# A change to a kernel

A Trainium2 kernel in raw Bass. Each change is traced through the code before it is run; then its result is given, and at the end why.

## The inputs

From the reference program:

~~~python
kernel_name = 'mk_seq_preln_d2_jaxref_r8_0fda52'
~~~

The reference program's inputs, by name, type and shape:

~~~text
L0_attn_x: float32 [2, 1024, 128]
L0_attn_norm_attn_w: float32 [128]
L0_attn_Wq: float32 [128, 128]
L0_attn_Wk: float32 [128, 32]
L0_attn_Wv: float32 [128, 32]
L0_attn_Wo: float32 [128, 128]
L0_attn_qn_w: float32 [8]
L0_attn_kn_w: float32 [8]
L0_attn_ssm_norm_w: float32 [128]
L0_attn_Wx: float32 [128, 320]
L0_attn_Wdt: float32 [64, 128]
L0_attn_bdt: float32 [128]
L0_attn_A_log: float32 [128, 128]
L0_attn_Dp: float32 [128]
L0_attn_Wsel: float32 [128, 128]
L0_attn_bsel: float32 [128]
L0_attn_sel_gate: float32 [128]
L0_attn_Wimp: float32 [128, 128]
L0_attn_bimp: float32 [128]
L0_attn_Wg: float32 [128, 128]
L0_attn_bg: float32 [128]
L0_attn_Wout: float32 [128, 128]
L0_attn_norm_ffn_w: float32 [128]
L0_attn_W1: float32 [128, 1024]
L0_attn_W2: float32 [512, 128]
L0_ffn_scores: float32 [512, 8]
L0_ffn_expert_weights: float32 [512, 2]
L0_ffn_expert_indices: int32 [512, 2]
L0_ffn_w1: float32 [8, 128, 512]
L0_ffn_w2: float32 [8, 512, 128]
L0_ffn_bias: float32 [128]
L1_attn_W_dq: float32 [32, 128]
L1_attn_W_uq: float32 [128, 32]
L1_attn_W_dkv: float32 [32, 128]
L1_attn_W_uk: float32 [128, 32]
L1_attn_W_uv: float32 [128, 32]
L1_attn_W_o: float32 [128, 128]
L1_ffn_w_r1: float32 [128, 32]
L1_ffn_b_r1: float32 [32]
L1_ffn_w_r2: float32 [32, 8]
L1_ffn_b_r2: float32 [8]
L1_ffn_w_h1: float32 [128, 32]
L1_ffn_b_h1: float32 [32]
L1_ffn_w_h2: float32 [32, 1]
L1_ffn_b_h2: float32 [1]
L1_ffn_expert_w1: float32 [8, 256, 64]
L1_ffn_expert_b1: float32 [8, 64]
L1_ffn_expert_w2: float32 [8, 64, 384]
L1_ffn_expert_b2: float32 [8, 384]
L1_ffn_w_s1: float32 [256, 64]
L1_ffn_b_s1: float32 [64]
L1_ffn_w_s2: float32 [64, 384]
L1_ffn_b_s2: float32 [384]
L1_ffn_shared_weight: float32 []
L1_ffn_w_f1: float32 [128, 256]
L1_ffn_b_f1: float32 [256]
L1_ffn_w_f2: float32 [256, 128]
L1_ffn_b_f2: float32 [128]
L1_ffn_integration_weight: float32 [128]
L1_ffn_mu: float32 [128]
~~~

## The kernel

This version passes the check below. Parts that the changes do not touch are left out, as marked.

~~~python
import numpy as np
import concourse.bass as bass
from concourse import mybir
from contextlib import ExitStack, contextmanager
F32 = mybir.dt.float32
BF16 = mybir.dt.bfloat16
I32 = mybir.dt.int32
ALU = mybir.AluOpType
ACT = mybir.ActivationFunctionType
AX = mybir.AxisListType
D = 128
BATCH, SEQ = 2, 1024
# ... lines 13 to 18 left out
GROUPS = 4
# ... lines 20 to 48 left out
        self.bank = [pairs[i // 2][:, i % 2, :] for i in range(8)]
# ... lines 50 to 80 left out
    def m(self, name, rows=128, lo=0, n=None):
        o = MOFF[name] + lo
        return self.mats[0:rows, o:o + (MATS[name] - lo if n is None else n)]
    def m_at(self, name, rows, cols=None):
# ... lines 85 to 87 left out
    def c(self, name, rows=128):
# ... lines 89 to 95 left out
        n[0] += 1
        ins.then_inc(sem, 1)
        eng.wait_ge(sem, n[0])
    return link
def blocks(n):
    return range(n // BLK)
def sl(i, w=BLK):
    return slice(i * w, (i + 1) * w)
Q_ORDER = [0, 0, 0, 1, 1, 1, 2, 2, 2]
K_ORDER = [0, 1, 2] * 3
def attention(k, tag, q_lin, k_lin, k_heads, v, causal, attn_t, front, units, tok=None, residual=False,
              probs=()):
    nc = k.nc
    scale = float(HD) ** -0.5
    shared = k_heads == GROUPS
    nk = 1 if shared else 4
    ROWS = 9 * HD
    MROW = ROWS
    KROWS = MROW + 3
    QT = SEQ // TILE
    UNITS = 2 * GROUPS
    CONSTS = 4 if causal else 1
    RING = 3
    COMBINE = 900
    with ExitStack() as ctx:
        qa = [k.sb(f"{tag}_qa{i}", [128, 4, SEQ], BF16, ctx) for i in range(RING)]
        ka = [k.sb(f"{tag}_ka{i}", [128, nk, SEQ], BF16, ctx) for i in range(RING)]
        probs = [*probs, *(k.sb(f"{tag}_probs{i}", [128, 2, BLK], F32, ctx) for i in range(4 - len(probs)))]
        mx = k.sb(f"{tag}_mx", [128, QT, 4], F32, ctx)
        mneg = k.sb(f"{tag}_mneg", [128, QT, 4], F32, ctx)
        mres = k.sb(f"{tag}_mres", [128, QT, 4], F32, ctx)
        mparts = k.sb(f"{tag}_mparts", [128, QT, 3, 4], BF16, ctx)
        mrow = k.sb(f"{tag}_mrow", [12, 2, BLK], BF16, ctx)
        osb = k.sb(f"{tag}_osb", [128, BLK], F32, ctx)
        rden = k.sb(f"{tag}_rden", [128, 4, 4], F32, ctx)
        if tok is None:
            tok = k.sb(f"{tag}_tok", [128, T], F32, ctx)
        attn_tok = tok[:, :].rearrange("p (t m) -> p t m", m=HEADS * HD)
        ident_b = k.sb(f"{tag}_identb", [128, 128], BF16, ctx)
        ones = k.sb(f"{tag}_ones", [3, SEQ], BF16, ctx)
        mask_kq = k.sb(f"{tag}_maskkq", [128, 128], BF16, ctx)
        mask_wide = k.sb(f"{tag}_maskwide", [128, SEQ], BF16, ctx) if causal else None
        scores_max = [p.rearrange("p h t -> p (h t)") for p in k.pair[0:2]]
        scores_exp = [k.bank[4], k.bank[5]]
        out_acc = k.bank[6]
        turned = k.bank[7]
        max_units = []
        for qt in range(QT):
            for j in range(4):
                max_units.append((qt, j, SEQ if not causal else (qt + 1) * TILE))
        exp_units = []
        for qb in range(2):
            for kt in range(QT if not causal else 4 * (qb + 1)):
                c0 = max(0, kt * TILE - qb * BLK) if causal else 0
                for hp in range(2):
                    exp_units.append((qb, kt, hp, c0))
        NM, NE = len(max_units), len(exp_units)
        half_end = [max(s for s, u in enumerate(exp_units) if u[0] == qb) for qb in range(2)]
        MID = half_end[0] + 1
        DUE = MID - 6
        weight = [1.0 if not causal else 0.36 + 0.74 * (BLK - c0) / BLK for _, _, _, c0 in exp_units]
        reached = [sum(weight[0:s]) for s in range(NE + 1)]
        cost = [n + 70 for _, _, n in max_units]
        first_half = sum(1 for u in max_units if u[0] < QT // 2)
        joined = [COMBINE if causal and n in (first_half - 1, NM - 1) else 0 for n in range(NM)]
        whole = sum(cost) + sum(joined)
        own_from = min(n for n in range(NM + 1) if sum(cost[n:]) * reached[NE] <= sum(cost) * reached[DUE + 1])
        stream = [(0, n) for n in range(own_from, NM)] + [(1, n) for n in range(own_from)]
        places, done, spent = [], 0, 0
        for place in range(2 * NE):
            upto = done
            share = reached[place // 2] + weight[place // 2] * (1 + place % 2) / 2
            while upto < NM and spent + cost[stream[upto][1]] / 2 <= whole * share / reached[NE]:
                n = stream[upto][1]
                spent += cost[n] + joined[n]
                upto += 1
            places.append(stream[done:upto])
            done = upto
        assert done == NM
        assert own_from >= first_half
# ... lines 176 to 182 stand in the diff
        ones_in = [k.sem(f"{tag}_ones_in{i}") for i in range(RING)]
        max_scored = k.sem(f"{tag}_max_scored")
        max_taken = k.sem(f"{tag}_max_taken")
        mparts_ready = [k.sem(f"{tag}_mparts_ready{h}") for h in range(2)]
        mturned = [k.sem(f"{tag}_mturned{h}") for h in range(2)]
        mrow_ready = [k.sem(f"{tag}_mrow_ready{h}") for h in range(2)]
        mrow_sent = [k.sem(f"{tag}_mrow_sent{h}") for h in range(2)]
        exp_scored = k.sem(f"{tag}_exp_scored")
        probs_ready = k.sem(f"{tag}_probs_ready")
        pv_done = k.sem(f"{tag}_pv_done")
        osb_ready = k.sem(f"{tag}_osb_ready")
        oturned = k.sem(f"{tag}_oturned")
        normed = k.sem(f"{tag}_normed")
        own_dve = k.sem(f"{tag}_own_dve")
        own_norm = k.sem(f"{tag}_own_norm")
        final_turned = k.sem(f"{tag}_final_turned")
        final_copied = k.sem(f"{tag}_final_copied")
        vst = [k.sb(f"{tag}_vst{i}", [128, QT, nk, 32], F32, ctx) for i in range(2)]
        vst_cleared = k.sem(f"{tag}_vst_cleared")
        vstaged = k.sem(f"{tag}_vstaged")
        first_of = [min(i for i, u in enumerate(units) if u[1] == b) for b in range(2)]
        front.borrow(probs, qa, ka, ident_b, const_ready)
        front.mparts_ready = mparts_ready
        def load_k(eng, i, j):
            g, b = units[i]
            heads = slice(g, g + 1) if shared else slice(4 * g, 4 * g + 4)
            eng.dma_start(ka[i % RING][HD * j:HD * j + HD, :, :], k_lin[K_ORDER[j], :, heads, sl(b, SEQ)])\
                .then_inc(loaded[i % 2], 16)
# ... lines 211 to 216 stand in the diff
                        sp.wait_ge(front.sent[b][p], 32)
                    if i < RING and p == 0:
                        front.before_ring(sp, i)
# ... lines 220 to 233 stand in the diff
                    for p in range(3):
                        load_part(i, p)
                def rows(i, half):
                    sp.wait_ge(mrow_ready[half], i + 1)
                    for p in range(3):
                        sp.dma_start(qa[i % RING][MROW + p:MROW + p + 1, :, sl(half)],
                                     mrow[4 * p:4 * p + 4, half, :]).then_inc(mrow_sent[half], 16)
                front.sync_first(sp, load_part)
                if first_of[1 - units[0][1]] == 1:
                    front.sync_second(sp)
                    load(1)
                    rows(0, 0)
                else:
                    load(1)
                    rows(0, 0)
                    front.sync_second(sp)
# ... lines 250 to 257 stand in the diff
            def _(pool):
                nc.gpsimd.memset(ones[:, :], 1.0).then_inc(ones_set, 1)
                pool.wait_ge(ones_set, 1)
                front.gpsimd_first(pool)
                nc.gpsimd.tensor_copy(ident_b[:, :], k.m("ident")).then_inc(const_ready, 1)
                if causal:
                    nc.gpsimd.tensor_copy(mask_kq[:, :], k.m("mask_kq")).then_inc(const_ready, 1)
                    nc.gpsimd.memset(mask_wide[:, 0:SEQ - TILE], 0.0).then_inc(const_ready, 1)
                    nc.gpsimd.tensor_copy(mask_wide[:, SEQ - TILE:], k.m("mask_qk")).then_inc(const_ready, 1)
                pool.wait_ge(const_ready, CONSTS)
                for i in range(2):
                    nc.gpsimd.memset(vst[i][:, :, :, :], 0.0).then_inc(vst_cleared, 1)
                    pool.wait_ge(vst_cleared, 2 * i + 1)
                    nc.gpsimd.memset(vst[i][:, :, :, HD:HD + 1], 1.0).then_inc(vst_cleared, 1)
                    pool.wait_ge(vst_cleared, 2 * i + 2)
                front.gpsimd_second(pool)
                front.gpsimd_third(pool)
            @block.tensor
            def _(pe):
                def kj(j):
                    return 0 if shared else j
                def quad(out, lhs, rhs, start=True):
                    for t in range(4):
                        last = nc.tensor.matmul(out[sl(t, 32), :], lhs[:, sl(t, 32)], rhs, start=start, stop=True,
                                                skip_group_check=True)
                    return last
                def max_unit(i, n):
                    qt, j, w = max_units[n]
                    if n == 0:
                        pe.wait_ge(loaded[i % 2], 18 * 16 * (i // 2 + 1))
                    pe.wait_ge(max_taken, NM * i + max(n - 1, 0))
                    out = scores_max[n % 2]
                    for lo in range(0, w, BLK):
                        hi = min(lo + BLK, w)
                        ins = quad(out[:, lo:hi], qa[i % RING][0:ROWS, j, sl(qt, TILE)],
                                   ka[i % RING][0:ROWS, kj(j), lo:hi])
                    ins.then_inc(max_scored, 1)
# ... lines 295 to 301 stand in the diff
                                                ident_b[:, :], start=True, stop=True)
                    last.then_inc(mturned[half], 1)
                def exp_unit(i, s, halves=(0, 1)):
                    qb, kt, hp, c0 = exp_units[s]
                    if s == 0 and 0 in halves:
                        pe.wait_ge(mrow_sent[0], 48 * (i + 1))
                        if i < RING:
                            pe.wait_ge(ones_in[i], 16)
                    if s == MID and 0 in halves:
                        pe.wait_ge(mrow_sent[1], 48 * (i + 1))
                    for jj in halves:
                        if i > 0 or s > 0:
                            pe.wait_ge(probs_ready, 2 * (NE * i + s) + jj - 1)
                        j = 2 * hp + jj
                        out = scores_exp[jj]
                        diag = causal and kt // 4 == qb
                        ins = quad(out[:, c0:BLK], ka[i % RING][0:KROWS, kj(j), sl(kt, TILE)],
                                   qa[i % RING][0:KROWS, j, qb * BLK + c0:(qb + 1) * BLK])
                        if diag:
                            ins = quad(out[:, c0:c0 + TILE], ident_b[:, :], mask_kq[:, :], start=False)
                        ins.then_inc(exp_scored, 1)
                def pv_quad(i, kt_slot, vstage, part):
                    qb, kt, _, c0 = exp_units[kt_slot]
                    if part == 0:
                        pe.wait_ge(probs_ready, 2 * (NE * i + kt_slot + 2))
                        if kt_slot == 0:
                            pe.wait_ge(vstaged, i + 1)
                        if kt_slot == 0 or kt_slot == MID:
                            pe.wait_ge(osb_ready, 2 * i + qb)
                    mid = (c0 + BLK) // 2
                    cols = slice(c0, mid) if part == 0 else slice(mid, BLK)
                    for j in range(4):
                        last = nc.tensor.matmul(out_acc[32 * j:32 * j + 32, cols], vstage[:, kt, kj(j), :],
                                                probs[(kt_slot + j // 2) % 4][:, j % 2, cols],
                                                start=kt == 0 and part == 0,
                                                stop=kt_slot + 1 == half_end[qb], skip_group_check=True)
                    if part == 1:
                        last.then_inc(pv_done, 2)
                def turn_out(i, qb):
                    pe.wait_ge(osb_ready, 2 * i + qb + 1)
                    pe.wait_ge(normed, 2 * i + qb)
# ... lines 343 to 349 stand in the diff
                def first_pass(i, place):
                    for ahead, n in places[place]:
                        if i + ahead < UNITS:
                            max_unit(i + ahead, n)
                def filler(bank):
                    quad(bank, ident_b[:, :], ident_b[:, :].unsqueeze(1).to_broadcast([128, 4, 128]))
# ... lines 356 to 363 stand in the diff
                        elif odd and i > 0:
                            products_with_v = (i - 1, NE - 2, vst[1 - i % 2])
                        else:
                            products_with_v = None
                        if products_with_v:
                            pv_quad(*products_with_v, 0)
                        exp_unit(i, s, (0,))
                        first_pass(i, 2 * s)
                        exp_unit(i, s, (1,))
                        if s == turn_at[1]:
                            turn_max(i, 1)
                        if s == turn_at[0] and i + 1 < UNITS:
                            turn_max(i + 1, 0)
# ... lines 377 to 383 stand in the diff
                front.tensor_first(pe)
                pe.wait_ge(const_ready, CONSTS)
                for n in range(own_from):
                    max_unit(0, n)
                    front.tensor_second(pe, n)
                    if n >= (own_from - 6 if causal else 8):
                        filler(scores_exp[0][:, :])
                    if n == first_half + 1:
                        turn_max(0, 0)
                for i in range(UNITS):
                    body(i)
                for part in range(2):
                    pv_quad(UNITS - 1, NE - 2, vst[1], part)
                turn_out(UNITS - 1, 1)
                pe.wait_ge(normed, 16)
                for n in range(NBLK):
                    if n >= 2:
                        pe.wait_ge(final_copied, n - 1)
                    for t in range(4):
                        last = nc.tensor.matmul(k.bank[n % 2][:, sl(t, TILE)], attn_tok[:, 4 * n + t, :],
                                                k.m("ident"), start=True, stop=True)
                    last.then_inc(final_turned, 1)
            @block.scalar
            def _(act):
                def rows(i, half):
                    act.wait_ge(mturned[half], i + 1)
                    if i > 0:
                        act.wait_ge(mrow_sent[half], 48 * i)
                    nc.scalar.copy(mrow[:, half, :], turned[0:12, :]).then_inc(mrow_ready[half], 1)
                def out_copy(i, qb):
                    act.wait_ge(pv_done, NE * i + half_end[qb] + 1)
                    act.wait_ge(oturned, 2 * i + qb)
                    nc.scalar.copy(osb[:, :], out_acc[:, :]).then_inc(osb_ready, 1)
                def body(i):
                    for s in range(NE):
                        qb, kt, hp, c0 = exp_units[s]
                        if i > 0 or s >= 4:
                            act.wait_ge(pv_done, NE * i + s - 3)
                        for jj in range(2):
                            act.wait_ge(exp_scored, 2 * (NE * i + s) + jj + 1)
                            nc.scalar.activation(probs[s % 4][:, jj, c0:BLK], scores_exp[jj][:, c0:BLK], ACT.Exp,
                                                 scale=scale).then_inc(probs_ready, 1)
                        if s == 1 and i > 0:
                            out_copy(i - 1, 1)
                        if s == MID + 1:
                            out_copy(i, 0)
                        if s == 3 and i + 1 < UNITS:
                            stage(i + 1)
                        if s == turn_at[1]:
                            rows(i, 1)
                        if s == turn_at[0] and i + 1 < UNITS:
                            rows(i + 1, 0)
                def stage(i):
                    g, b = units[i]
                    if i == 0:
                        act.wait_ge(vst_cleared, 4)
                    if i > 1:
                        act.wait_ge(pv_done, NE * (i - 1))
                    if i == first_of[b]:
                        front.v_wait(act, b)
                    heads = slice(g, g + 1) if shared else slice(4 * g, 4 * g + 4)
                    nc.scalar.copy(vst[i % 2][:, :, :, 0:HD], v[:, b * QT:(b + 1) * QT, heads, :]).then_inc(vstaged, 1)
                front.scalar_first(act)
                front.scalar_second(act)
                stage(0)
                rows(0, 0)
                front.scalar_third(act)
                for i in range(UNITS):
                    body(i)
                out_copy(UNITS - 1, 1)
                for n in range(NBLK if not residual else 0):
                    act.wait_ge(final_turned, n + 1)
                    nc.scalar.copy(attn_t[:, sl(n)], k.bank[n % 2][:, :]).then_inc(final_copied, 1)
            @block.vector
            def _(dve):
                def link(ins, value, sem=own_dve):
                    ins.then_inc(sem, 1)
                    dve.wait_ge(sem, value)
                def take_max(i, n):
                    qt, j, w = max_units[n]
                    dve.wait_ge(max_scored, NM * i + n + 1)
                    out = scores_max[n % 2][:, 0:w]
                    if causal:
                        nc.vector.tensor_tensor_reduce(out, out, mask_wide[:, SEQ - w:SEQ], 1.0, -BIG, ALU.add, ALU.max,
                                                       mx[:, qt, j:j + 1]).then_inc(max_taken, 1)
                    else:
                        nc.vector.reduce_max(mx[:, qt, j:j + 1], out, AX.X).then_inc(max_taken, 1)
                def combine(i, half):
                    base = 8 * i + 4 * half
                    qts = slice(4 * half, 4 * half + 4)
                    mn, mr, mp = mneg[:, qts, :], mres[:, qts, :], mparts[:, qts, :, :]
                    dve.wait_ge(max_taken, NM * i + (first_half if half == 0 else NM))
                    if i > 0:
                        dve.wait_ge(mturned[half], i)
                    link(nc.vector.tensor_scalar_mul(mn, mx[:, qts, :], -1.0), base + 1)
                    link(nc.vector.tensor_copy(mp[:, :, 0, :], mn), base + 2)
                    link(nc.vector.tensor_tensor(mr, mn, mp[:, :, 0, :], ALU.subtract), base + 3)
                    link(nc.vector.tensor_copy(mp[:, :, 1, :], mr), base + 4)
                    nc.vector.tensor_tensor(mp[:, :, 2, :], mr, mp[:, :, 1, :], ALU.subtract)\
                        .then_inc(mparts_ready[half], 1)
                    dve.wait_ge(mparts_ready[half], i + 1)
                def out_norm(i, qb):
                    dve.wait_ge(oturned, 2 * i + qb + 1)
                    dve.wait_ge(normed, 2 * i + qb)
                    tv = turned[:, :].rearrange("p (t j c) -> p t j c", t=4, j=4)
                    link(nc.vector.reciprocal(rden[:, :, :], tv[:, :, :, 8]), 2 * i + qb + 1, own_norm)
                    g, b = units[i]
                    t0 = b * QT + 4 * qb
                    dst = attn_tok[:, t0:t0 + 4, sl(g, 32)].rearrange("p t (j c) -> p t j c", j=4)
                    nc.vector.tensor_tensor(dst, tv[:, :, :, 0:8],
                                            rden[:, :, :].unsqueeze(3).to_broadcast([128, 4, 4, 8]), ALU.mult)\
                        .then_inc(normed, 1)
                def body(i):
                    for s in range(NE):
                        for ahead, n in places[2 * s] + places[2 * s + 1]:
                            if i + ahead < UNITS:
                                take_max(i + ahead, n)
                            if (ahead, n) == (0, NM - 1):
# ... lines 502 to 508 stand in the diff
                front.vector_first(dve)
                dve.wait_ge(const_ready, CONSTS)
                for n in range(own_from):
                    take_max(0, n)
                    front.vector_second(dve, n)
                    if n == first_half - 1:
                        combine(0, 0)
                for i in range(UNITS):
                    body(i)
                out_norm(UNITS - 1, 1)
                for n in range(NBLK if residual else 0):
                    dve.wait_ge(final_turned, n + 1)
                    nc.vector.tensor_tensor(k.x[:, sl(n)], k.x[:, sl(n)], k.bank[n % 2][:, :], ALU.add)\
                        .then_inc(final_copied, 1)
class HybridFront:
    Q_BANK = [0, 2, 1, 3]
    ROT_BANK = [1, 3, 6, 0]
    def __init__(self, k, d, ctx, scan, rall, sqc, v, attn_t):
        self.k, self.d = k, d
        self.scan, self.rall, self.sqc, self.v = scan, rall, sqc, v
        self.wn = k.sb("wn", [128, 192], ctx=ctx)
        self.rotw = k.sb("rotw", [128, 128], ctx=ctx)
        self.rotk = k.sb("rotk", [32, 32], ctx=ctx)
        self.wc = k.sb("wc", [128, 320], ctx=ctx)
        self.wkt = k.sb("wkt", [32, 128], ctx=ctx)
        self.wr = k.sb("wr", [128, 160], ctx=ctx)
        self.tq = scan.bt[:, :].rearrange("p (c t) -> p c t", c=2)
        self.tk = k.sb("rope_k", [128, 2, BLK], ctx=ctx)
        self.sqq = [scan.ct[:, sl(i)] for i in range(2)]
        self.sqk, self.y0 = scan.ct[:, sl(2)], scan.ct[:, sl(3)]
        self.ya = k.sb("norm_step", [128, BLK], ctx=ctx)
        self.rs_tok = k.sb("rs_tok", [128, NT], ctx=ctx)
        self.qparts = [scan.xparts[:, i, :] for i in range(3)]
        self.kparts = [scan.xparts[:, 3, sl(i)] for i in range(3)]
        self.stage = [k.sb(f"made_ahead{i}", [128, SEQ // TILE, TILE], ctx=ctx) for i in range(2)]
        self.q_main = [attn_t[:, sl(b)] for b in blocks(T)]
        self.q_rest = [self.stage[b // 2].rearrange("p t m -> p (t m)")[:, sl(b % 2)] for b in blocks(T)]
        self.k_main, self.k_rest = (k.sb(f"front_work{i}", [128, BLK], ctx=ctx)[:, :] for i in range(2))
        self.tables_in = k.sem("front_tables_in")
        self.scaled = k.sem("front_scaled")
        self.fold_made = k.sem("front_fold_made")
        self.fold_copied = k.sem("front_fold_copied")
        self.kturn_copied = k.sem("front_kturn_copied")
        self.wr_made = k.sem("front_wr_made")
        self.wr_ready = k.sem("front_wr_ready")
        self.stat_c_done = k.sem("front_stat_c_done")
        self.q_made = k.sem("front_q_made")
        self.sqq_ready = k.sem("front_sqq_ready")
        self.k_made = k.sem("front_k_made")
        self.sqk_ready = k.sem("front_sqk_ready")
        self.rot_made = k.sem("front_rot_made")
        self.kr_made = k.sem("front_kr_made")
        self.s_made = k.sem("front_s_made")
        self.y0_ready = k.sem("front_y0_ready")
        self.rall_ready = k.sem("front_rall_ready")
        self.cos_done = k.sem("front_cos_done")
        self.sin_done = k.sem("front_sin_done")
        self.roped = k.sem("front_roped")
        self.spread_made = k.sem("front_spread_made")
        self.unit_ready = k.sem("front_unit_ready")
        self.rest_first = k.sem("front_rest_first")
        self.rest_second = k.sem("front_rest_second")
        self.own_act = k.sem("front_own_act")
        self.own_dve = k.sem("front_own_dve")
        self.v_made = k.sem("front_v_made")
        self.rs_made = k.sem("front_rs_made")
        self.rs_copied = k.sem("front_rs_copied")
        self.v_taken = k.sem("front_v_taken")
        self.made_ahead = k.sem("front_made_ahead")
        self.kept = scan.kept
        self.scan_in = k.sem("front_scan_in")
        self.part_ready = [[k.sem(f"front_part_ready{h}{p}") for p in range(3)] for h in range(2)]
        self.sent = [[k.sem(f"front_sent{h}{p}") for p in range(3)] for h in range(2)]
    def send(self, sp, h, p):
        sp.wait_ge(self.part_ready[h][p], 2)
        sp.dma_start(self.d["q_lin"][p][:, sl(h, SEQ)], self.qparts[p][:, sl(h, SEQ)]).then_inc(self.sent[h][p], 16)
        sp.wait_ge(self.part_ready[h][p], 3)
        lin = self.d["k_lin"][p, 0:32, sl(h, SEQ)].rearrange("c (n t) -> n c t", n=2)
        sp.dma_start(lin, self.kparts[p][sl(h, 64), :]).then_inc(self.sent[h][p], 16)
    def sync_first(self, sp, load_part):
# ... lines 589 to 592 left out
        load_part(0, 0)
        self.send(sp, 0, 2)
        load_part(0, 1)
        load_part(0, 2)
# ... lines 597 to 632 left out
    def before_ring(self, sp, slot):
# ... lines 634 to 664 left out
        bank, wc = k.bank, self.wc
# ... lines 666 to 749 left out
        bank = k.bank
# ... lines 751 to 797 left out
        bank = k.bank
# ... lines 799 to 845 left out
        rows = slice(0, 64)
# ... lines 847 to 918 left out
def prepare(k, d, ctx, x_in, consts_in, rest_in, scan, hc, rall, sqc):
# ... lines 920 to 980 left out
    with nc.Block() as block:
        @block.tensor
        def _(pe):
            def product(what, b):
# ... lines 985 to 992 left out
                elif what == "z":
# ... lines 994 to 996 left out
                elif what == "sel":
                    ins = nc.tensor.matmul(out[:, :], k.m("Wsel"), x, start=True, stop=True)
                elif what == "B":
                    ins = nc.tensor.matmul(out[:, :], k.m("Wx", lo=R_DT, n=N_STATE), x, start=True, stop=True)
                elif what == "C":
                    ins = nc.tensor.matmul(out[:, :], k.m("Wx", lo=R_DT + N_STATE, n=N_STATE), x, start=True, stop=True)
                elif what == "imp":
                    pe.wait_ge(xg_ready, b + 1)
                    ins = nc.tensor.matmul(out[:, :], k.m("Wimp"), xg[:, sl(b)], start=True, stop=True)
                elif what == "g":
                    ins = nc.tensor.matmul(out[:, :], k.m("Wg"), xg[:, sl(b)], start=True, stop=True)
                elif what == "r1":
# ... lines 1009 to 1181 left out
def scan_states(k, ctx, scan, dt_rows, ahead, ssm_in):
# ... lines 1183 to 1219 left out
    UNITS = 16
    STEPS = D // UNITS
# ... lines 1222 to 1231 left out
    with nc.Block() as block:
        @block.sync
        def _(sp):
            def load(b, jj, n):
                row = dt_rows[bass.ds(32 * (n % 4) + 4 * jj + n // 4, 1), b * SEQ:(b + 1) * SEQ]
                u = UNITS * step_of(b, jj) + n
                if n + 2 in AHEAD_UNITS:
                    q = AHEAD_UNITS.index(n + 2)
                    place = NA * step_of(b, jj) + q
                    after(sp, ua_turned, place - 2, place, 3)
                    source = ahead[bass.ds(NA * (jj + STEPS * b) + q, 1)].rearrange("n p t m -> (n p) t m")
                    sp.dma_start(ua[q % 3][:, :, :], source).then_inc(ua_arrived[q % 3], 16)
                after(sp, decay_ready, u - 3, u, 4)
                sp.dma_start(dt[n % 4][:, :], row.to_broadcast([128, SEQ])).then_inc(dt_arrived[n % 4], 16)
            for b in range(2):
                for n in range(UNITS):
                    load(b, 0, n)
                with sp.Fori(1, STEPS) as jj:
                    for n in range(UNITS):
                        load(b, jj, n)
        @block.tensor
        def _(pe):
            def fill(b, jj, n):
                s = step_of(b, jj)
                u = UNITS * s + n
# ... lines 1257 to 1279 left out
            def reduce(b, jj, jp, h):
                s = step_of(b, jj)
                if h == 0:
                    pe.wait_ge(col_ready, 4 * s + jp + 1)
                    pe.wait_ge(hc_ready, UNITS * s + 4 * jp + 4)
# ... lines 1285 to 1299 left out
            def step(b, jj, last):
                first = isinstance(jj, int) and jj == 0
                for n in range(UNITS):
                    if n % 2 == 1:
# ... lines 1304 to 1309 left out
                        elif not first:
                            reduce(b, jj - 1, 3, h)
                        elif b == 1:
# ... lines 1313 to 1315 left out
                    if n + AHEAD < UNITS:
                        fill(b, jj, n + AHEAD)
                    elif not last:
                        fill(b, jj + 1, n + AHEAD - UNITS)
                    elif b == 0:
                        fill(1, 0, n + AHEAD - UNITS)
# ... lines 1322 to 1334 left out
        def _(act):
            nc.scalar.activation(k.warm[:, :], k.m("ident")[0:1, 0:1], ACT.Exp)
            def columns(b, jj):
                s = step_of(b, jj)
                after(act, decay_ready, UNITS * s, s, 1)
# ... lines 1340 to 1345 left out
            def decay(b, jj, n):
                jp, g = n // 4, n % 4
                s = step_of(b, jj)
                u = UNITS * s + n
# ... lines 1350 to 1360 left out
            def step(b, jj):
                columns(b, jj)
                for n in range(UNITS):
# ... lines 1364 to 1371 left out
        def _(dve):
            nc.vector.memset(zero[:, :], 0.0).then_inc(zeroed, 1)
            def unit(b, jj, n):
                s = step_of(b, jj)
                u = UNITS * s + n
# ... lines 1377 to 1383 left out
                elif n in AHEAD_UNITS:
# ... lines 1385 to 1399 left out
            for b in range(2):
                for n in range(UNITS):
# ... lines 1402 to 1404 left out
                with dve.Fori(1, STEPS) as jj:
                    for n in range(UNITS):
# ... lines 1407 to 1409 left out
        def _(pool):
# ... lines 1411 to 1415 left out
            def unit(b, jj, n):
                s = step_of(b, jj)
                u = UNITS * s + n
# ... lines 1419 to 1426 left out
            for b in range(2):
                for n in range(UNITS):
                    unit(b, 0, n)
                with pool.Fori(1, STEPS) as jj:
                    for n in range(UNITS):
                        unit(b, jj, n)
class MiddleFront:
# ... lines 1434 to 1450 left out
        self.rows = k.sb("moe_rows", [3 * EXPERTS, MOE_T], BF16, ctx)
# ... lines 1452 to 1500 left out
    def borrow(self, probs, qa, ka, ident_b, const_ready):
# ... lines 1502 to 1512 left out
        for slot in (2, 1):
            pieces = [t[slot].rearrange("p h t -> p (h t)")[:, sl(i, SEQ)] for t in (qa, ka) for i in range(4)]
# ... lines 1515 to 1522 left out
    def sync_first(self, sp, load_part):
# ... lines 1524 to 1530 left out
        for p in range(3):
            load_part(0, p)
# ... lines 1533 to 1557 left out
    def before_ring(self, sp, slot):
        for p in range(3 if slot else 0):
            sp.wait_ge(self.sent[2 - slot][p], 32)
# ... lines 1561 to 1563 left out
    def group_stats(self, n, members):
        nc, k = self.k.nc, self.k
        for i, slot in enumerate(members):
            last = nc.tensor.matmul(k.bank[n][sl(i, 32), :], k.m("mean128").to_broadcast([128, 32]), self.csq[slot],
# ... lines 1568 to 1571 left out
        rows = sl(i, 32)
# ... lines 1573 to 1583 left out
    def tensor_first(self, pe):
        k, nc = self.k, self.k.nc
        bank, order, NC = k.bank, self.GLU_ORDER, self.CHUNKS
# ... lines 1587 to 1674 left out
        def weights(e):
            if e >= 2:
                pe.wait_ge(self.weighted, 4 * (e - 1))
            elif e == 1:
# ... lines 1679 to 1749 left out
    def scalar_first(self, act):
        k, nc = self.k, self.k.nc
        bank, order, NC = k.bank, self.GLU_ORDER, self.CHUNKS
# ... lines 1753 to 1762 left out
        def centred_square(i, n, slot):
# ... lines 1764 to 1766 left out
            nc.scalar.activation(self.csq[slot], bank[n][:, :], ACT.Square).then_inc(self.csq_ready, 1)
# ... lines 1768 to 1853 left out
    def vector_first(self, dve):
        k, nc = self.k, self.k.nc
        bank, order, NC = k.bank, self.GLU_ORDER, self.CHUNKS
# ... lines 1857 to 1909 left out
        def keep(i, n, slot):
            dve.wait_ge(self.csq_ready, i + 1)
            nc.vector.tensor_copy(self.c_kept[slot], bank[n][:, :]).then_inc(self.c_copied, 1)
# ... lines 1913 to 1919 left out
        def normed(i, n, out, slot, sem):
            dve.wait_ge(self.spread_made, i + 1)
            dve.wait_ge(self.c_copied, max(i + 1, 3))
            nc.vector.tensor_tensor(out, self.c_kept[slot], bank[n][:, :], ALU.mult).then_inc(sem, 1)
        self.keep, self.group_newton, self.normed = keep, group_newton, normed
# ... lines 1925 to 1957 left out
        normed(0, 6, self.hs, 0, self.hs_ready)
        normed(1, 7, k.hn[:, sl(2)], 1, self.hn_ready)
        normed(2, 4, k.hn[:, sl(3)], 2, self.hn_ready)
        add(3)
        for n in range(EXPERTS * NC):
# ... lines 1963 to 1986 left out
            if n == 23:
                normed(3, 7, k.hn[:, sl(1)], 0, self.hn_ready)
# ... lines 1989 to 1992 left out
    def vector_second(self, dve, n):
# ... lines 1994 to 1996 left out
        if n == 14:
            self.normed(4, 6, k.hn[:, sl(0)], 1, self.hn_ready)
# ... lines 1999 to 2009 left out
def refine(k, d, ctx, y):
# ... lines 2011 to 2084 left out
    normed = k.sem("route_normed")
# ... lines 2086 to 2104 left out
    WIDE = 2 * (PAIRS + 1)
    RING = WIDE + 2
    RINGS = RING * (NBLK - 1)
# ... lines 2108 to 2138 left out
    with nc.Block() as block:
        @block.tensor
        def _(pe):
# ... lines 2142 to 2167 left out
            def router():
                for b in range(NBLK):
                    pe.wait_ge(normed, b + 1)
# ... lines 2171 to 2205 left out
            def ring(first, count):
                for n in range(first, first + count):
                    b, r = 1 + n // RING, n % RING
# ... lines 2209 to 2215 left out
            def hidden(u, lo=0, hi=PAIRS + 1):
# ... lines 2217 to 2219 left out
                if u == 0:
                    pe.wait_ge(normed, NBLK)
# ... lines 2222 to 2235 left out
            def control(u, comp, s):
# ... lines 2237 to 2252 left out
                for p in range(PAIRS):
# ... lines 2254 to 2259 left out
                    elif count and p % 2:
# ... lines 2261 to 2329 left out
        def _(act):
# ... lines 2331 to 2349 left out
            def ring(first, count):
                for n in range(first, first + count):
                    b, r = 1 + n // RING, n % RING
# ... lines 2353 to 2452 left out
        def _(dve):
            link = linker(dve, own_dve)
            def normalise():
# ... lines 2456 to 2462 left out
                for b in range(NBLK):
                    dve.wait_ge(norms_spread, b + 1)
                    dve.wait_ge(c_copied, b + 1)
                    nc.vector.tensor_tensor(xi[:, sl(b)], c_kept[b], k.bank[(5, 6, 7, 0)[b]][:, :], ALU.mult)\
                        .then_inc(normed, 1)
# ... lines 2468 to 2513 left out
            def mask(u):
# ... lines 2515 to 2517 left out
                elif u < NBLK:
                    dve.wait_ge(ring_copied, RING * u)
# ... lines 2520 to 2679 left out
def build_program(nc, d, y):
    with ExitStack() as ctx:
        k = Core(nc, ctx)
        scratch = {}
        for name, rows in (("q", HEADS), ("k", HEADS)):
# ... lines 2685 to 2708 left out
        with ExitStack() as layer:
            attn_t = k.sb("attn_t", [128, T], ctx=layer)
            ssm_in = k.sb("ssm_in", [128, T], ctx=layer)
            with ExitStack() as kept:
                scan = ScanInputs(k, kept, ahead_kept)
                with ExitStack() as normed:
                    rall = k.sb("norms", [128, BLK], ctx=normed)
                    sqc = [k.sb(f"centred_squares{i}", [128, 2, BLK], ctx=normed) for i in range(2)]
# ... lines 2717 to 2830 left out
~~~

## The check

Each version is built for the chip and then run in the instruction-level simulator with its race detector on. The run must end, and the outputs must be finite and agree with the reference within bounds. A version can fail by a data race, a semaphore race, a deadlock, NaN or inf, wrong values, a read of memory that it has not written, or a refusal by the build. The simulator fills memory that was never written with NaN and refuses most reads of bytes that still belong to an earlier tile.

## Change 1, to the kernel above

~~~diff
--- before.py
+++ after.py
@@ -176,7 +176,10 @@
         def slot_of(unit):
             return next(p for p in range(2 * NE) if unit in places[p]) // 2
         done_half = [slot_of((1, first_half - 1)), slot_of((0, NM - 1))]
-        turn_at = [done_half[0] + 2, max(done_half[1] + 2, 4)]
+        turn_at = [done_half[0] + 2, done_half[1] + 2]
+        OUT_AT = 5 if causal else 3
+        LOAD_SLOT = [5, 14, 18] if causal else [13, 19, 23]
+        LOAD_SPAN = [6, 4, 4]
         loaded = [k.sem(f"{tag}_loaded{i}") for i in range(2)]
         const_ready = k.sem(f"{tag}_const")
         ones_set = k.sem(f"{tag}_ones_set")
@@ -211,6 +214,10 @@
         with nc.Block() as block:
             @block.sync
             def _(sp):
+                def pace(i, p, n):
+                    if i >= 2:
+                        slot = LOAD_SLOT[p] + n * LOAD_SPAN[p] // 6
+                        sp.wait_ge(exp_scored, 2 * (NE * (i - 2) + slot))
                 def load_part(i, p):
                     g, b = units[i]
                     if i == first_of[b]:
@@ -220,14 +227,17 @@
                         sp.wait_ge(ones_set, 1)
                         sp.dma_start(ka[i][MROW:KROWS, :, :], ones[:, :].unsqueeze(1).to_broadcast([3, nk, SEQ]))\
                             .then_inc(ones_in[i], 16)
-                    elif p == 0:
-                        sp.wait_ge(exp_scored, 2 * NE * (i - RING + 1))
                     if i >= 2 and p == 0:
                         sp.wait_ge(loaded[i % 2], 18 * 16 * (i // 2))
+                    done = 0
                     for j in range(9):
                         if K_ORDER[j] == p:
+                            pace(i, p, done)
+                            done += 1
                             load_k(sp, i, j)
                         if Q_ORDER[j] == p:
+                            pace(i, p, done)
+                            done += 1
                             sp.dma_start(qa[i % RING][HD * j:HD * j + HD, :, :],
                                          q_lin[Q_ORDER[j], :, 4 * g:4 * g + 4, sl(b, SEQ)]).then_inc(loaded[i % 2], 16)
                 def load(i):
@@ -250,8 +260,13 @@
                 for i in range(UNITS):
                     rows(i, 1)
                     if i + 2 < UNITS:
-                        load(i + 2)
-                    if i + 1 < UNITS:
+                        load_part(i + 2, 0)
+                    if causal and i + 1 < UNITS:
+                        rows(i + 1, 0)
+                    if i + 2 < UNITS:
+                        load_part(i + 2, 1)
+                        load_part(i + 2, 2)
+                    if not causal and i + 1 < UNITS:
                         rows(i + 1, 0)
                 front.sync_third(sp)
             @block.gpsimd
@@ -295,7 +310,9 @@
                 def turn_max(i, half):
                     pe.wait_ge(mparts_ready[half], i + 1)
                     if i > 0:
-                        pe.wait_ge(normed, 2 * i - 1 + half)
+                        pe.wait_ge(normed, 2 * i - 1 + (half if not causal else 0))
+                    if causal and half == 1:
+                        pe.wait_ge(mrow_ready[0], i + 1)
                     for t in range(4):
                         last = nc.tensor.matmul(turned[0:12, sl(t, TILE)],
                                                 mparts[:, 4 * half + t, :, :].rearrange("p a j -> p (a j)"),
@@ -343,7 +360,7 @@
                     if qb == 0:
                         pe.wait_ge(mrow_ready[1], i + 1)
                     elif i + 1 < UNITS:
-                        pe.wait_ge(mrow_ready[0], i + 2)
+                        pe.wait_ge(mrow_ready[1 if causal else 0], i + 2)
                     for t in range(4):
                         last = quad(turned[:, sl(t, TILE)], osb[:, sl(t, TILE)], k.m("ident"))
                     last.then_inc(oturned, 1)
@@ -356,8 +373,8 @@
                 def body(i):
                     for s in range(NE):
                         odd = s % 2 == 1
-                        if causal and i == 0 and s in (1, 2, 3, 4, 7, 8, 9, 10):
-                            pe.wait_ge(mrow_ready[0 if s < 7 else 1], 1)
+                        if causal and i == 0 and s in (1, 2, 3, 6, 7, 8, 9, 10):
+                            pe.wait_ge(mrow_ready[0 if s < 6 else 1], 1)
                             filler(turned[:, :])
                         if odd and s > 1:
                             products_with_v = (i, s - 3, vst[i % 2])
@@ -377,7 +394,7 @@
                         first_pass(i, 2 * s + 1)
                         if products_with_v:
                             pv_quad(*products_with_v, 1)
-                        if s == 3 and i > 0:
+                        if s == OUT_AT and i > 0:
                             turn_out(i - 1, 1)
                         if s == MID + 3:
                             turn_out(i, 0)
@@ -502,7 +519,7 @@
                                 combine(i, 1)
                             if (ahead, n) == (1, first_half - 1) and i + 1 < UNITS:
                                 combine(i + 1, 0)
-                        if s == 3 and i > 0:
+                        if s == OUT_AT and i > 0:
                             out_norm(i - 1, 1)
                         if s == MID + 3:
                             out_norm(i, 0)
~~~

### Trace

1. Hunks in order.
- `turn_at[1]` loses its floor of 4; `OUT_AT`, `LOAD_SLOT` and `LOAD_SPAN` are new constants.
- New `pace` on SP waits on `exp_scored`.
- `load_part`: the wait `2 * NE * (i - RING + 1)` goes, and `pace` precedes each of six DMAs into `qa`/`ka`.
- SP main loop: if causal, `rows(i + 1, 0)` moves between parts 0 and 1 of load i+2.
- `turn_max`: if causal, the `normed` count drops for half 1 and a wait on `mrow_ready[0]` is added (bank 7, `turned`).
- `turn_out` with qb 1: if causal, waits on `mrow_ready[1]`.
- Filler slots on `turned` change to 1, 2, 3, 6..10, with the split at 6.
- `turn_out(i-1, 1)` on PE and `out_norm(i-1, 1)` on DVE move from slot 3 to `OUT_AT`.

2. Schedule numbers, causal.
- `exp_units` has 8 + 16 entries, so NE = 24, NM = 32, MID = 8, DUE = 2.
- Costs per qt are 198, 326, ..., 1094, four each: 20672; `whole` = 22472.
- `reached[3]` = 3.115 and `reached[24]` = 21.96, so the tail may cost 20672·3.115/21.96 = 2932. Two units cost 2188 and three cost 3282, so `own_from` = 30.
- The budget is 1023.3 per share. (0,30) needs 547 and place 0 gives 563. (0,31) needs 1641 and place 2 gives 1688, so slot 1. Hence `turn_at[1]` = 3 (it was 4).
- (1,15): 3088 + 5658 + 291 = 9037. Slot 9 ends at 8985 and slot 10 opens at about 9547. Hence `turn_at[0]` = 12.

3. Schedule numbers, not causal. NE = 32, MID = 16, every cost is 1094, `own_from` = 21. (0,31) falls in slot 10 and (1,15) in slot 26, so `turn_at` = [28, 12]. The old floor never bound here, and `OUT_AT` = 3, so this order on `turned` is unchanged.

4. Does the removed wait leave a ring slot open? Load i overwrites the slot of unit i-3, whose last readers end at `exp_scored` = 2·NE·(i-2). `pace` waits for `2 * (NE * (i - 2) + slot)` with slot at least 5 (causal) or 13. For i = 3, causal, that is 58 against the old 48. PE matmuls complete in program order per the Trainium skill's TensorE page, so the earlier max units of that slot are finished too. Every DMA follows a `pace` call, and i = 2 merely gains a wait. The wait is stronger than the one removed.

5. Slots asked for. `K_ORDER` and `Q_ORDER` give three entries each per part, so n is 0..5. Causal: 5..10, then 14,14,15,16,16,17, then 18,18,19,20,20,21. Not causal: 13..18, 19..22 and 23..26 at most. All are below NE. The inner `done` is local to `load_part`, so the outer list counter is untouched.

6. Can SP block PE for ever, causal? Iteration i runs `rows(i,1)`, part 0 of i+2, `rows(i+1,0)`, parts 1 and 2.
- `rows(i,1)` needs ACT's copy at slot 3. PE needs its DMAs only at slot 8, so slots 0..7 run freely.
- Part 0 needs up to 10 exp units; after `rows(i,1)` slots 8 and up are open.
- `rows(i+1,0)` needs ACT at slot 12 of body i, after `turn_max(i+1,0)` in PE slot 12. PE in body i needs load i+1, which iteration i-1 issued in full.
- Parts 1 and 2 need at most 21 units of body i, which need nothing more from SP. Body i+1 slot 0 needs `mrow_sent[0]`, issued already.
- Last trips: i = 6 has no load and issues `rows(7,0)`; i = 7 issues `rows(7,1)` only.
No cycle.

7. Not causal: parts wait to slot 26 of body i, with `rows(i,1)` already sent, since ACT copies it at slot 12 and PE wants it at 16. `rows(i+1,0)` becomes ready at slot 28, after the loads. The queue order is the old one and drains.

8. Bank 7 order, causal body(i): `turn_max(i,1)` at 3, `turn_out(i-1,1)` at 5, `turn_out(i,0)` at 11, `turn_max(i+1,0)` at 12. Each overwrite against the last reader:
- At 3: the previous content is `turn_max(i,0)`, read by ACT `rows(i,0)`. The line `pe.wait_ge(mrow_ready[0], i + 1)` covers it. The earlier `out_norm(i-1,0)` raises `normed` to 2i-1, exactly the count kept.
- At 5, for argument i-1: `mrow_ready[1]` must reach i+1, which is ACT's `rows(i,1)` copy of the slot-3 data.
- At 11: `normed` >= 2i, raised by `out_norm(i-1,1)`.
- At 12: `normed` >= 2(i+1)-1 = 2i+1, raised by `out_norm(i,0)`.
- The final `turn_out(7,1)` skips the row wait, but `normed` >= 15 covers `out_norm(7,0)`.
The PSUM page of the Trainium skill treats any two engines on one bank and quadrant as a collision; these waits order every pair here.

9. Would the old `normed` count have deadlocked? 2i for half 1 needs `out_norm(i-1,1)`, now after slot 3; lowering it to 2i-1 removes that cycle.

10. Waits around slots 3 to 5 for i = 1.
- DVE: slot 1 does `take_max(1,31)` and `combine(1,1)`, needing `mturned[1]` >= 1 from body 0. `mparts_ready[1]` becomes 2, so PE passes.
- ACT: `out_copy(0,1)` at slot 1 needs `pv_done` 24, from `pv_quad(0,22)` in PE slot 1. At slot 3, `stage(2)` needs the same 24, then `rows(1,1)` needs `mturned[1]` >= 2 and `mrow_sent[1]` >= 48; both come.
- PE slot 5: `osb_ready` 2, `normed` 1, `mrow_ready[1]` 2 all arrive. DVE at slot 5 takes places 10 and 11, scored before PE's turn, then waits `oturned` 2.
- ACT slot 4 needs `pv_done` 25, from part 1 of `pv_quad(1,0)` at the end of PE slot 3, which waits on nothing of ACT's slot 4.
- `osb` reuse: `out_copy(i,0)` at slot 9 needs `oturned` 2i, raised at slot 5.
Everything moves.

11. Fillers, i = 0. Slots 1..3 wait for `mrow_ready[0]` 1, so ACT has read the first rows. The slot-3 filler precedes `turn_max(0,1)`. Slots 4 and 5 have none, so the turned rows survive until ACT copies them. Slots 6..10 wait for `mrow_ready[1]` 1, set by ACT at slot 3. Slot 11 then writes `turn_out(0,0)` over junk with start set. `stage(1)` stood before `rows(0, 1)` already.

12. Semaphores. `mrow_sent[0]` cannot mix trips: ACT refuses `rows(i+1,0)` until 48·(i+1) has landed. `loaded[i % 2]` keeps its guard `18 * 16 * (i // 2)`. `own_norm` counts keep their order, since `out_norm(i-1,1)` still precedes `out_norm(i,0)`, and `own_dve` bases keep theirs, since `combine(i,1)` still precedes `combine(i+1,0)`.

13. Weighing: no fault found. The riskiest access is `turn_max(i,1)` writing bank 7 before `turn_out(i-1,1)`, closed by `pe.wait_ge(mrow_ready[0], i + 1)` on one side and `mrow_ready[1 if causal else 0]` on the other. The version is expected to pass.

Verdict before the run: it passes the check (chance of passing: 90 in 100).

### Result

The version passed the check. It also gave the right result on a Trainium2 chip.

## Why change 1 passed

A near version failed with a data race:

~~~text
PsumBankConflict: PSUM bank conflict (core 0): Activation READ(banks6_7) and the earlier PE WRITE(banks6_7) both use PSUM bank 7, partitions 0-31, and nothing orders them: the earlier instruction is PE instruction #8531 and engine Activation is only synchronized with PE instructions through #8518.
Prior Instruction I-15535 :  PE Matmult wait:S[attn1_mrow_ready0]>=1 out=[dt.float32@banks6_7_set+512:[[1024, 32], [1, 512]]] in=[dt.bfloat16@attn1_identb_set:[[128, 128], [0, 4], [1, 128]], dt.bfloat16@attn1_identb_set:[[128, 128], [1, 32]]] start_tensor_calc=True stop_tensor_calc=True tile_size=(128, 32) tile_position=(0, 0) 
[cut]
~~~

From that version to this one:

~~~diff
--- before.py
+++ after.py
@@ -374,6 +374,6 @@
                     for s in range(NE):
                         odd = s % 2 == 1
-                        if causal and i == 0 and s in (1, 2, 3, 4, 7, 8, 9, 10):
-                            pe.wait_ge(mrow_ready[0 if s < 7 else 1], 1)
+                        if causal and i == 0 and s in (1, 2, 3, 6, 7, 8, 9, 10):
+                            pe.wait_ge(mrow_ready[0 if s < 6 else 1], 1)
                             filler(turned[:, :])
                         if odd and s > 1:
~~~

The tightest place is PSUM bank 7 (`turned`) in causal body 0. Without the floor `max(..., 4)`, `turn_at[1]` becomes 3, so `turn_max(0, 1)` writes `turned` in slot 3 and the scalar engine's `rows(0, 1)` reads it.

The near version still ran `filler(turned[:, :])` in slot 4, after a wait on `mrow_ready[0]` >= 1 that the first half's copy had already met. That wait does not cover the second copy. The message fits: a PE Matmult with `wait:S[attn1_mrow_ready0]>=1`, reading `attn1_identb`, writing bank 7 as #8531, while Activation is synchronized only through #8518. The reader is not named; it is likely the `rows(0, 1)` copy.

The passing version moves that filler to slot 6 and splits at `s < 6`, so each filler after slot 3 waits on `mrow_ready[1]`, raised by that copy. In the kernel before the change `turn_at[1]` was 4, and the slot-4 filler came before `turn_max(0, 1)` in PE program order.

The rule is in the message, and the PSUM page of the Trainium skill agrees: two engines on one bank and quadrant must be ordered, reads included. This version also ran correctly on the chip; the near version on a chip is not run.

The trace in hindsight. Step 11 decided it, resting on step 2's `turn_at[1]` = 3: no filler in slots 4 and 5, and those in 6 to 10 wait on `mrow_ready[1]`. Step 13 ranks another bank 7 write as riskiest.

Step 4 is false in "Every DMA follows a `pace` call": in `load_part` the `ones` DMA into `ka[i][MROW:KROWS, :, :]` precedes it. It runs only for i below RING = 3, so no slot of an earlier unit is overwritten. The six `qa`/`ka` DMAs do follow `pace`.

Recounted and right: `own_from` 30 and 21, `turn_at` [12, 3] and [28, 12], 58 against 48, `normed` 2i-1 and 15.

The pass settles the queue order of steps 6 and 10.

To carry over. When a change moves a write to a shared PSUM bank and quadrant one slot earlier, recheck every filler write to that bank and quadrant in the slots after it: it must be ordered after the newest reader, for instance by a wait on that reader's semaphore, not only after the one before.
